# A change to a kernel

A Trainium2 kernel in raw Bass. Each change is traced through the code before it is run; then its result is given, and at the end why.

## The inputs

From the reference program:

~~~python
kernel_name = 'mk_seq_postln_d2_jaxref_r8_d6b08e'
~~~

The reference program's inputs, by name, type and shape:

~~~text
L0_attn_embedding: float32 [4, 1024, 128]
L0_attn_Wq: float32 [128, 128]
L0_attn_bq: float32 [128]
L0_attn_Wk: float32 [128, 128]
L0_attn_bk: float32 [128]
L0_attn_Wv: float32 [128, 128]
L0_attn_bv: float32 [128]
L0_attn_Wo: float32 [128, 128]
L0_attn_bo: float32 [128]
L0_ffn_wqkv: float32 [2, 128, 1536]
L0_ffn_q_scale: float32 [2, 64]
L0_ffn_k_scale: float32 [2, 64]
L0_ffn_wo: float32 [2, 512, 128]
L0_ffn_ln_g: float32 [2, 128]
L0_ffn_ln_b: float32 [2, 128]
L0_ffn_w1: float32 [2, 128, 682]
L0_ffn_b1: float32 [2, 682]
L0_ffn_w2: float32 [2, 341, 128]
L0_ffn_b2: float32 [2, 128]
L1_attn_ln_w: float32 [128]
L1_attn_ln_b: float32 [128]
L1_attn_w_q: float32 [128, 128]
L1_attn_w_kv: float32 [128, 256]
L1_attn_w_o: float32 [128, 128]
L1_attn_theta: float32 []
L1_ffn_w_gate: int32 [384, 128]
L1_ffn_w_up: int32 [384, 128]
L1_ffn_w_down: int32 [128, 384]
~~~

## The kernel

This version passes the check below. Parts that the changes do not touch are left out, as marked.

~~~python
from contextlib import ExitStack
import numpy as np
import concourse.bass as bass
from concourse import mybir
ACT = mybir.ActivationFunctionType
ALU = mybir.AluOpType
AX = mybir.AxisListType
F32 = mybir.dt.float32
BF16 = mybir.dt.bfloat16
I32 = mybir.dt.int32
P = 128
B = 4
S = 1024
D = 128
T = B * S
TILES = T // P
CH = 512
CT = CH // P
H = 16
HD = D // H
VW = 32
# ... lines 22 to 24 left out
WH = 8
WD = 64
INNER = WH * WD
WINDOW = 64
KEYS = WINDOW + P
PAIRS = WH // 2
HALF = WH // 2
HIDDEN = 341
HW = HD + 1
SQ2 = HD * HD
QUADS = HD * (HD + 1) // 2
# ... lines 36 to 41 left out
    def __init__(self, eng, sem, per, i, passed=None):
        self.eng, self.sem, self.per, self.i, self.n, self.passed = eng, sem, per, i, 0, passed
# ... lines 44 to 53 left out
class Scope:
# ... lines 55 to 59 left out
    def ps(self, name, shape, dt=F32):
        return self.ctx.enter_context(self.nc.psum_tensor(f"{self.tag}_{name}", shape, dt))
    def sem(self, name):
        handle = self.nc.alloc_semaphore(name=f"{self.tag}_{name}")
        if not self.handles:
            self.signals.callback(self.clear)
        self.handles.append(handle)
        return handle
# ... lines 68 to 80 left out
        for sem in self.sems:
            eng.wait_ge(sem, self.count)
class Kept:
    LOADS = 8 + 2 * (5 + 14) + 5 + 3
    def __init__(self, nc, ctx, early):
# ... lines 86 to 91 stand in the diff
        self.gain, self.bias = s.sb("gain", [P, 1]), s.sb("bias", [P, 1])
        self.raw = s.sb("raw", [P, 3, 3 * P], I32)
# ... lines 94 to 101 left out
        self.pos = s.sb("pos", [P, S // P])
        self.basef = s.sb("basef", [P, HD // 2])
        self.hi16 = s.sb("hi16", [P, 1], BF16)
        self.ang = s.sb("ang", [P, 4, S // P, HD // 2])
        self.trig = s.sb("trig", [P, 2, S // P, HD // 2])
        self.rt = s.sb("rt", [P, 4, S // P, HD])
        self.rope = s.sb("rope", [P, 2, S])
        self.wswap = s.sb("wswap", [P, D])
# ... lines 110 to 115 left out
        self.token_rows = s.sb("token_rows", [P, TILES, D])
        self.mixer_in = {"N": s.sb("N", [P, 2, CT, D]), "HT": s.sb("HT", [P, 2, CH]), "mhalf": s.sb("mhalf", [P, CT]),
# ... lines 118 to 123 left out
        self.wo0 = s.sb("wo0", [P, D])
        self.bo0 = s.sb("bo0", [P, D])
        self.local = [{"wqkv": s.sb(f"wqkv{n}", [P, 3 * INNER]), "wo": s.sb(f"lwo{n}", [P, PAIRS, D]),
                       "scales": s.sb(f"scales{n}", [P, 2, WD]), "tab": s.sb(f"tab{n}", [P, 4, S // P, WD])} for n in range(2)]
# ... lines 128 to 133 stand in the diff
        def bring(dst, src):
            eng.dma_start(dst, src).then_inc(self.arrived, 16)
        if share == 0:
# ... lines 137 to 143 left out
            for layer in range(2):
                k = self.local[layer]
                bring(k["wqkv"][:, :], a["L0_ffn_wqkv"][layer])
# ... lines 147 to 172 left out
    def prepare_tables(self, pool, layer):
        pool.wait_ge(self.arrived, 16 * self.LOADS)
        nc, half_d, k = self.nc, WD // 2, self.local[layer]
        for z in range(2):
            cos, sin = k["tab"][:, 2 * z, :, :], k["tab"][:, 2 * z + 1, :, :]
            g = k["scales"][:, z, :].rearrange("p (a d) -> p a d", a=1)
            nc.gpsimd.tensor_tensor(cos, cos, g.broadcast_to([P, S // P, WD]), ALU.mult).then_inc(self.ready, 1)
# ... lines 180 to 245 left out
    def spread_rows(self, pool):
        pool.wait_ge(self.rope_ready, 8)
        for z in range(2):
            one = self.rt[:, z].rearrange("p t (a d) -> p t a d", a=1)
            self.nc.gpsimd.tensor_copy(self.rows[:, z], one.broadcast_to([P, S // P, H, HD])).then_inc(self.spread, 1)
# ... lines 251 to 321 left out
    def prepare_casts(self, pool):
# ... lines 323 to 327 left out
        for e in range(2):
            nc.gpsimd.tensor_copy(self.wswap[:, e:D:2], self.wqkv[:, 1 - e:D:2]).then_inc(self.ready, 1)
# ... lines 330 to 338 left out
        last = nc.vector.bn_stats(stats[:, t, :], x[:, t, :])
# ... lines 340 to 342 left out
        last = nc.vector.bn_aggr(mv[:, t, :], stats[:, t, :])
    st.then_wait(last)
    return nc.vector.tensor_scalar(veps[:, :], mv[:, :, 1], EPS, None, ALU.add)
def phase_l0_project(nc, s, kept, a, x, wq, bq, wk, bk, wv, bv, q_parts, k_parts, v_all, zero_rows, zeros_d, operands):
# ... lines 347 to 350 left out
    with s.ctx:
        ident, bvr = kept.ident, kept.mixer_in["N"][:, 0, 0, :]
        w = {n: s.sb("w" + n, [P, D]) for n in "qkv"}
        bias = {n: s.sb("b" + n, [P, 1]) for n in "qk"}
        bqs = s.sb("bqs", [P, 1])
        X = s.sb("X", [P, 2, CT, D])
        XT = s.sb("XT", [P, 2, CH])
# ... lines 358 to 365 stand in the diff
        cleared = s.sem("cleared")
        first_in, batch_in = s.sem("first_in"), s.sem("batch_in")
# ... lines 368 to 370 left out
        made = {n: s.sem("made" + n) for n in "qkv"}
        taken = {n: s.sem("taken" + n) for n in "qkv"}
# ... lines 373 to 375 left out
        with nc.Block() as block:
            RUNS = [(0, 3), (3, 2), (5, 1)]
            def keys_of(eng, b, signal, cols=slice(0, S)):
                for part, (band, n) in enumerate(RUNS):
                    first = GROUP_ROWS * (b // GB) + band * HD
                    of_head = k_parts[part:part + 1, 0:HD, b * S + cols.start:b * S + cols.stop]
# ... lines 382 to 442 left out
            def _(pe):
# ... lines 444 to 450 left out
                def project(c):
                    pe.wait_ge(xt_ready, c + 1)
                    for n in "qk":
                        if c > 1:
                            pe.wait_ge(taken[n], c - 1)
                        nc.tensor.matmul(pM[n][c % 2][:, :], w[n][:, :], XT[:, c % 2, :], start=True, stop=True).then_inc(made[n], 1)
# ... lines 457 to 473 left out
            def _(act):
# ... lines 475 to 478 left out
                def take_turned(c):
# ... lines 480 to 482 left out
                    nc.scalar.copy(XT[:, c % 2, :], pT[c % 2][:, :]).then_inc(xt_ready, 1)
# ... lines 484 to 540 left out
class ProjectTail:
# ... lines 542 to 545 left out
        self.nc, self.kept, self.attn, self.landing, self.following = nc, kept, attn, landing, following
# ... lines 547 to 549 left out
        self.room, self.AT = kept.mixer_in, kept.mixer_in["HT"]
        self.pX, self.pY = pX, [None] * self.HALF + [pS[y // 2][:, y % 2, :] for y in range(4)]
# ... lines 552 to 555 left out
    def banks(self, slot):
        for i in range(self.HALF):
            self.pY[i] = self.pX[slot][:, :]
        return [self.pX[(slot + 1) % 3], self.pX[(slot + 2) % 3]]
# ... lines 560 to 599 left out
    def take(self, eng, copy, i, pT):
        eng.wait_ge(self.turned, i + 1)
        if i > 1:
            eng.wait_ge(self.made, i - 1)
        copy(self.AT[:, i % 2, :], pT[i % 2][:, :]).then_inc(self.at_ready, 1)
# ... lines 605 to 618 left out
    def add(self, dve, i):
# ... lines 620 to 622 left out
        self.nc.vector.tensor_tensor(x, self.pY[i].rearrange("p (t d) -> p t d", t=CT), x, ALU.add).then_inc(self.added, 1)
# ... lines 624 to 687 left out
def phase_l0_heads(nc, s, ended, kept, a, q_parts, k_parts, v_all, attn, operands, x_out_d, landing, following):
    UNITS = 2 * H
    NT = S // P
    HQ = S // 2
# ... lines 692 to 694 left out
    RING = 3
# ... lines 696 to 701 left out
    with s.ctx:
        ident = kept.ident
        Q, K, V = operands
        E = [s.sb(f"E{j}", [P, B, HQ]) for j in range(SLOTS)]
# ... lines 706 to 710 left out
        O = s.sb("O", [P, HQ])
        OS = s.sb("OS", [P, HQ])
        inv = s.sb("inv", [P, QT, B])
# ... lines 714 to 722 stand in the diff
        exped = s.sems("exped")
        summed = s.sems("summed", SLOTS)
# ... lines 725 to 752 left out
        class Banks:
            def __init__(self):
                self.at, self.last = 0, ["top"] * RING
            def take(self, kind="top"):
                slot, held = self.at % RING, self.last[-RING]
                back = RING - 1 - sum(k != "top" for k in self.last[len(self.last) - RING:])
                self.at += 1
                self.last.append(kind)
                return slot, held, back
# ... lines 762 to 767 left out
        with nc.Block() as block:
# ... lines 769 to 820 left out
            def _(pool):
# ... lines 822 to 832 left out
                nc.gpsimd.memset(ones[:, :], 1.0).then_inc(constants, 1)
# ... lines 834 to 878 left out
            def _(pe):
                banks = Banks()
# ... lines 881 to 977 left out
                pT = tail.banks(banks.at % RING)
# ... lines 979 to 988 left out
            def _(act):
                banks = Banks()
                kept.sines(act)
                load(act, 1, 1, K, k_parts, 1)
                def take_sums(n):
                    act.wait_ge(summed[LAST], (NT // SLOTS) * (n.n + 1))
                    act.wait_ge(o_turned, n.n)
                    nc.scalar.copy(O[:, :], pO[:, :]).then_inc(o_ready, 1)
                def take_neg(m):
# ... lines 998 to 1001 left out
                    nc.scalar.copy(negp[m.z][:, :], pX[slot][0:MAX_ROWS * ROWS, 0:P]).then_inc(neg_split[m.z], 1)
                def take_out(n):
# ... lines 1004 to 1006 left out
                    nc.scalar.copy(OS[:, :], pX[slot][:, :]).then_inc(o_taken, 1)
# ... lines 1008 to 1010 left out
                def unit(n, before, after, after2):
                    for g in range(NT):
                        act.wait_ge(summed[g % SLOTS], (NT // SLOTS) * n.n + g // SLOTS)
                        for k in range(2):
                            act.wait_ge(scored[k], NT * n.n + g + 1)
                            nc.scalar.activation(E[g % SLOTS][:, 2 * k:2 * k + 2, :], pS[k][:, :, :], ACT.Exp).then_inc(exped[k], 1)
# ... lines 1017 to 1032 left out
                pT = tail.banks(banks.at % RING)
# ... lines 1034 to 1036 left out
            def _(dve):
                banks = Banks()
                def top(m, q):
                    if q == 0:
                        dve.wait_ge(folded[m.z], m.h)
                    for k in range(2):
                        slot, _, _ = banks.take()
                        dve.wait_ge(crossed, TOPS * m.n + 2 * q + k + 1)
                        nc.vector.tensor_reduce(top2[m.z][:, ROW_ORDER[q], k:k + 1], pX[slot][:, :], AX.X, ALU.max).then_inc(topped, 1)
# ... lines 1046 to 1084 left out
class LocalStart:
    def __init__(self, nc, s, kept, x_pad):
        self.nc, self.kept, self.x_pad = nc, kept, x_pad
        tiles = kept.rows[:, :, :, :, :].rearrange("p z t h d -> p z t (h d)")
        self.Hs, self.HT, self.Y = tiles[:, 0, 0:4, :], tiles[:, 1, 0:3, :], tiles[:, 1, 4:6, :]
        self.h_in = s.sems("h_in", 4)
        self.turned, self.ht_ready = s.sem("turned"), s.sem("ht_ready")
# ... lines 1092 to 1099 left out
    def take(self, act, bank):
        act.wait_ge(self.turned, 1)
        self.nc.scalar.copy(self.HT[:, 0, :], bank[:, 0:P]).then_inc(self.ht_ready, 1)
# ... lines 1103 to 1108 left out
class FfnFeed:
    def __init__(self, nc, room, s, mids, first_rows, weights):
        self.nc, self.mids, self.first_rows, self.weights = nc, mids, first_rows, weights
        self.room = {n: room.sb(n, shape) for n, shape in (
            ("H", [P, 2, CT, D]), ("X0", [P, 2, CT, D]), ("X1", [P, 2, CT, D]), ("HT", [P, 2, CH]), ("mhalf", [P, CT]),
            ("stats", [P, CT, 6]), ("mv", [P, 2, 2, CT, 2]), ("veps", [P, 2, 2, CT]), ("rstd", [P, 2, 2, CT]))}
        self.h_in, self.x_in = s.sems("h_in_f"), s.sems("x_in_f")
        self.mhalf_set, self.in_step, self.stats_passed = s.sem("mhalf_set_f"), s.sem("in_step"), s.sem("stats_passed")
        self.var_in, self.rstd_in, self.h_normed, self.turned, self.ht_ready = (
            s.sem(n) for n in ("var_in", "rstd_in", "h_normed", "turned_f", "ht_ready_f"))
# ... lines 1119 to 1136 left out
    def load_x(self, sp, n):
        layer, nn = n // self.CHUNKS, n % self.CHUNKS
        for r, x in enumerate(self.residuals(layer)):
            sp.dma_start(self.room[f"X{r}"][:, n % 2], self.rows(x, nn)).then_inc(self.x_in[n % 2], 16)
    def halves(self, pool):
        self.nc.gpsimd.memset(self.room["mhalf"][:, :], -0.5).then_inc(self.mhalf_set, 1)
# ... lines 1143 to 1171 left out
def phase_layers(nc, tensors, signals, kept, start, arrived, feed, pad, into_mixer, ended):
    NT = S // P
    RING = 4
# ... lines 1175 to 1177 left out
    KT = -(-HIDDEN // P)
# ... lines 1179 to 1182 left out
    X = s.sb("X", [P, 2, D])
    Hs, HT, Y = start.Hs, start.HT, start.Y
# ... lines 1185 to 1188 left out
    C = s.sb("C", [P, 2, 2, INNER])
    N = s.sb("N", [P, 2, 2, INNER])
    V = s.sb("V", [P, 2, INNER])
    VA = s.sb("VA", [P, 2, INNER])
    QT = s.sb("QT", [P, PAIRS, P])
    KTT = s.sb("KT", [P, PAIRS, 2, 2, WINDOW])
    nb = s.sb("nb", [P, 2, WH])
    tot, rec = (s.sb(n, [P, WH]) for n in ("tot", "rec"))
    E = s.sb("E", [P, 2, PAIRS, P])
    ET = s.sb("ET", [P, 2, PAIRS, P])
    OT = s.sb("OT", [P, PAIRS, P])
    G = [s.sb(f"G{k}", [P, CH]) for k in range(KT)]
    U = [s.sb(f"U{k}", [P, 2, CH]) for k in range(KT)]
    FY = s.sb("FY", [P, 2, CT, D])
# ... lines 1203 to 1212 stand in the diff
    s = signals
    mhalf_set = s.sem("mhalf_set")
    cleared, least_set = s.sem("cleared"), s.sem("least_set")
    h_in, turned, ht_ready = start.h_in, start.turned, start.ht_ready
    x_in, stored = s.sems("x_in"), s.sems("stored")
    v_low, v_high = s.sems("v_low"), s.sems("v_high")
    (qk_made, v_made, v_ready, squared, summed, clamped, inv_ready, spun,
     added, rotated, qk_turned, q_ready, k_ready, scored, biased, weighed, ot_ready, y_made, y_ready) = (
        s.sem(n) for n in "qk_made v_made v_ready squared summed clamped inv_ready spun "
        "added rotated qk_turned q_ready k_ready scored biased weighed ot_ready y_made y_ready".split())
# ... lines 1223 to 1225 left out
        s.sem(n) for n in ("down_made", "down_taken", "var_out", "rstd_out", "shift_out", "done"))
# ... lines 1227 to 1238 left out
    class Chunk:
# ... lines 1240 to 1244 left out
        def pair(self, k):
# ... lines 1246 to 1258 left out
        before = [(m, j) for m in range(n, -1, -1) for j in range(KT - 1, -1, -1) if (m, j) < (n, k) and CHUNK[m].pair(j) == p]
# ... lines 1260 to 1263 left out
    def run(layer, n, *ops):
        for op, offset, *rest in ops:
            if 0 <= n + offset < TILES:
                op(Tile(TILES * layer + n + offset), *rest)
# ... lines 1268 to 1271 left out
    with nc.Block() as block:
        @block.sync
        def _(sp):
# ... lines 1275 to 1290 left out
            def keep_low(t):
                sp.wait_ge(v_ready, t.k + 1)
                reach(sp, weighed, t.k - 1)
                sp.dma_start(VA[0:WINDOW, t.u, :], V[0:WINDOW, t.u, :]).then_inc(v_low[t.u], 16)
            def keep_high(t):
                if t.k + 1 < ALL:
                    sp.wait_ge(v_ready, t.k + 1)
                    reach(sp, weighed, t.k)
                    sp.dma_start(VA[WINDOW:P, 1 - t.u, :], V[WINDOW:P, t.u, :]).then_inc(v_high[1 - t.u], 16)
# ... lines 1300 to 1305 left out
            def store_x(n):
                sp.wait_ge(down_taken, n + 1)
                sp.dma_start(feed.rows(pad["l0"][:, 1:1 + S, :], n), token_rows[:, n]).then_inc(x_stored[n % 2], 16)
# ... lines 1309 to 1349 left out
        def _(pe):
            def turn(t):
                if t.k == 0:
                    return
                pe.wait_ge(h_in[t.ring], 32 * (t.per(RING) + 1))
                reach(pe, ht_ready, t.k)
                if t.kk == 0:
                    n, k = [(m, j) for m in range(CHUNKS) for j in range(KT) if CHUNK[m].pair(j) == 2][-1]
                    pe.wait_ge(hid_ready, KT * n + k + 1)
                    dst = pQK[:, 0, 0:P]
                elif t.kk < 3:
                    if t.layer:
                        pe.wait_ge(feed.ht_ready, CHUNKS * t.layer)
# ... lines 1363 to 1369 left out
            def qk(t):
                pe.wait_ge(ht_ready, t.k + 1)
# ... lines 1372 to 1375 left out
            def v(t):
                reach(pe, v_ready, t.k)
                if t.kk == 0:
                    pe.wait_ge(ht_ready, t.k + 3)
                nc.tensor.matmul(pV[:, :], HT[:, t.turn, :], t.wqkv[:, 2 * INNER:3 * INNER], start=True, stop=True).then_inc(v_made, 1)
# ... lines 1381 to 1388 left out
            def score(t):
                if t.k == 0:
                    pe.wait_ge(cleared, 2)
                pe.wait_ge(q_ready, t.k + 1)
# ... lines 1393 to 1414 left out
            def weigh(t):
                for r in range(2):
                    pe.wait_ge(et_ready[r], t.k + 1)
                pe.wait_ge(ht_ready, min(t.k + 5, TILES * (t.layer + 1)))
# ... lines 1419 to 1446 left out
            def up(n, k):
                m, p, before = CHUNK[n], CHUNK[n].pair(k), last_use(n, k)
                tiles = TILES * (m.layer + 1)
                pe.wait_ge(feed.ht_ready, n + 1)
                if before:
                    pe.wait_ge(hid_ready, KT * before[0] + before[1] + 1)
# ... lines 1453 to 1458 left out
                nc.tensor.matmul(banks[p][0][0:rows, :], m.wg[:, k * P:k * P + rows], feed.room["HT"][:, m.u, :], start=True, stop=True)
                nc.tensor.matmul(banks[p][1][0:rows, :], m.wu[:, k * P:k * P + rows], feed.room["HT"][:, m.u, :], start=True, stop=True)\
                    .then_inc(made, 1)
            def down(n):
                m = CHUNK[n]
                pe.wait_ge(hid_ready, KT * (n + 1))
# ... lines 1465 to 1494 left out
            def forward(layer):
# ... lines 1496 to 1515 left out
                if following:
                    run(layer + 1, -2, (turn, 3))
                up(n + 1, 1)
                down(n)
                if following:
                    run(layer + 1, -1, (qk, 2))
                up(n + 1, 2)
                if following:
                    run(layer + 1, -1, (turn, 3), (v, 1))
                down(n + 1)
            for layer in range(LAYERS):
# ... lines 1527 to 1532 stand in the diff
                if t.k == 0:
# ... lines 1534 to 1537 left out
                src = pQK[:, 0, 0:P] if t.kk == 0 else pV[:, t.kk * P:(t.kk + 1) * P] if t.kk < 3 else pO[:, 1, :]
                nc.scalar.copy(HT[:, t.turn, :], src).then_inc(ht_ready, 1)
            def square(t):
                act.wait_ge(qk_made, t.k + 1)
                reach(act, summed, t.k)
                nc.scalar.activation(SQ[:, :, :], pQK[:, :, :], ACT.Square).then_inc(squared, 1)
            def take_q(t):
                act.wait_ge(qk_turned, t.k + 1)
                reach(act, scored, t.k)
                nc.scalar.copy(QT[:, :, :], pS[t.u][:, 0, :, :]).then_inc(q_ready, 1)
            def take_k(t):
                act.wait_ge(qk_turned, t.k + 1)
                reach(act, scored, t.k)
                nc.scalar.copy(KTT[:, :, :, t.u, :], pS[t.u][:, 1, :, :].rearrange("p a (w c) -> p a w c", w=2)).then_inc(k_ready, 1)
            def take_o(t):
                act.wait_ge(weighed, t.k + 1)
                reach(act, y_made, t.k)
                nc.scalar.copy(OT[:, :, :], pO[:, :, :]).then_inc(ot_ready, 1)
# ... lines 1556 to 1563 left out
            def take_et(t, r):
                act.wait_ge(e_turned[r], t.k + 1)
                reach(act, weighed, t.k)
                nc.scalar.copy(ET[:, r, :, :], pS[t.u][:, r, :, :]).then_inc(et_ready[r], 1)
            def gate(n, k):
                m = CHUNK[n]
                act.wait_ge(made, KT * n + k + 1)
                reach(act, hid_ready, KT * (n - 1) + k + 1 if n else 0)
                rows = width[k]
                nc.scalar.activation(G[k][0:rows, :], banks[m.pair(k)][0][0:rows, :], ACT.Gelu, bias=m.own[0:rows, k:k + 1]).then_inc(gated, 1)
# ... lines 1574 to 1595 left out
            def forward(layer):
# ... lines 1597 to 1613 left out
                if following:
                    run(layer + 1, -3, (square, 3))
                gate(n + 1, 0)
                if following:
                    run(layer + 1, -3, (take_h, 4))
# ... lines 1619 to 1621 left out
                if following:
                    run(layer + 1, -2, (square, 3))
                gate(n + 1, 2)
                if following:
                    run(layer + 1, -2, (take_h, 4))
# ... lines 1627 to 1638 stand in the diff
            nc.gpsimd.memset(VA[:, 0, :], 0.0).then_inc(cleared, 1)
            nc.gpsimd.memset(sums[:, :, 1], 1e-24).then_inc(least_set, 1)
# ... lines 1641 to 1663 left out
            def power_out(n):
# ... lines 1665 to 1667 left out
                nc.gpsimd.tensor_tensor(rstd[:, m.u], veps[:, m.u], feed.room["mhalf"][:, :], ALU.pow).then_inc(rstd_out, 1)
# ... lines 1669 to 1696 left out
        def _(dve):
# ... lines 1698 to 1719 left out
            def take_v(t):
# ... lines 1721 to 1724 left out
                nc.vector.tensor_copy(V[:, t.u, :], pV[:, :]).then_inc(v_ready, 1)
# ... lines 1726 to 1739 left out
            def add_x(t):
# ... lines 1741 to 1743 left out
                nc.vector.tensor_tensor(Y[:, t.u, :], pO[:, 0, :], X[:, t.u, :], ALU.add).then_inc(y_ready, 1)
            def feed_take(n):
# ... lines 1746 to 1748 left out
                nc.vector.tensor_scalar(feed.room["HT"][:, m.u, :], m.turned_in(), m.own[:, 2 * KT:2 * KT + 1], m.own[:, 2 * KT + 1:2 * KT + 2],
                                        ALU.mult, ALU.add).then_inc(feed.ht_ready, 1)
            def hidden(n, k):
                m, rows = CHUNK[n], width[k]
                dve.wait_ge(gated, KT * n + k + 1)
# ... lines 1754 to 1756 left out
            def add_rows(n):
# ... lines 1758 to 1763 left out
                nc.vector.tensor_tensor(dst, pY.rearrange("p (t d) -> p t d", t=CT), feed.room["X0"][:, m.u], ALU.add).then_inc(down_taken, 1)
# ... lines 1765 to 1853 left out
class IntStart:
    def __init__(self, nc, s, sems, kept, hidden):
        self.nc, self.kept, self.hidden, self.KT = nc, kept, hidden, hidden // P
        self.weights = {"wg": s.sb("wg", [P, hidden]), "wu": s.sb("wu", [P, hidden]), "wd": s.sb("wd", [P, self.KT, D])}
        self.room = {"HT": s.sb("HT", [P, 2, CH])}
        self.rows = kept.token_rows[:, :, :].rearrange("p (c t) d -> p c t d", t=CT)
        self.weights_turned, self.weights_ready, self.turned, self.ht_ready = (
            sems.sem(n) for n in ("weights_turned", "weights_ready", "turned", "ht_ready"))
# ... lines 1862 to 1866 left out
    def take_weights(self, dve, banks):
        w = self.weights
        for z, dst in enumerate((w["wg"][:, :], w["wu"][:, :], w["wd"][:, :, :].rearrange("p t d -> p (t d)"))):
            dve.wait_ge(self.weights_turned, z + 1)
            self.nc.vector.tensor_copy(dst, banks[z][:, 0:self.hidden]).then_inc(self.weights_ready, 1)
    def turn(self, pe, bank, ident, n=0):
        if n > 0:
            pe.wait_ge(self.ht_ready, n)
# ... lines 1875 to 1877 left out
    def take(self, dve, bank, n=0):
        dve.wait_ge(self.turned, n + 1)
        self.nc.vector.tensor_copy(self.room["HT"][:, n % 2, :], bank).then_inc(self.ht_ready, 1)
def phase_ffn(nc, s, start, ended, kept, weights, c, gate, hidden, ln, norm_out, by_act, x_out_d=None, arrived=None, landing=None, following=None):
    KT = -(-hidden // P)
    width = [min(P, hidden - k * P) for k in range(KT)]
    CHUNKS = T // CH
    with s.ctx:
# ... lines 1886 to 1888 left out
        HT = start.room["HT"]
        token_rows = kept.token_rows[:, :, :].rearrange("p (c t) d -> p c t d", t=CT)
        G = [s.sb(f"G{k}", [P, CH]) for k in range(KT)]
        U = [s.sb(f"U{k}", [P, 2, CH]) for k in range(KT)]
        Y = s.sb("Y", [P, 2, CT, D])
        halves = s.sb("halves", [P, CT])
# ... lines 1895 to 1904 stand in the diff
            s.sem(n) for n in ("y_made", "y_taken", "var_out", "rstd_out", "shift_out", "done"))
        out_step, out_passed, x_summed, halves_set = (s.sem(n) for n in ("out_step", "out_passed", "x_summed", "halves_set"))
# ... lines 1907 to 1909 left out
        if ln:
            TERMS = [lambda u, r=r: start.room[f"X{r}"][:, u] for r in range(1, len(start.residuals))]
            TERMS.append(lambda u: start.b2r[:, :].rearrange("p (t d) -> p t d", t=1).broadcast_to([P, CT, D]))
        def residual(n):
            return start.room["X0"][:, n % 2] if ln else token_rows[:, n]
        with nc.Block() as block:
# ... lines 1916 to 1969 left out
            def _(pe):
                if not ln:
                    pe.wait_ge(start.weights_ready, 3)
                def step(n):
# ... lines 1974 to 1982 left out
                    if live(n):
                        pe.wait_ge(ht_ready, n + 1)
# ... lines 1985 to 2003 left out
            def _(act):
                def gate_of(n, k):
# ... lines 2006 to 2009 left out
                    nc.scalar.activation(G[k][0:m, :], pG[k][0:m, :], gate, bias=bias, scale=c).then_inc(gated[k], 1)
# ... lines 2011 to 2080 left out
class MixerStart:
    def __init__(self, nc, s, kept):
# ... lines 2083 to 2088 stand in the diff
        r = self.room
        if c == 0:
# ... lines 2091 to 2096 left out
    def take_stats(self, dve, c):
        r = self.room
# ... lines 2099 to 2109 left out
    def norm(self, act, c):
        r, u = self.room, c % 2
# ... lines 2112 to 2118 left out
    def turn(self, pe, bank, c=0):
        pe.wait_ge(self.h_normed, c + 1)
        if c > 0:
            pe.wait_ge(self.ht_ready, c)
# ... lines 2123 to 2128 stand in the diff
    def gpsimd(self, pool, n):
        if n in (5, 6):
# ... lines 2131 to 2140 left out
def phase_l1_attention(nc, s, kept, start, following, ended):
    NT = S // P
    QUARTER = HD // 2
    FORMS = QUADS + HD + 1
    PH = H // 2
    CHUNKS = 2 * B
    UP = [0, 4, 2, 6, 1, 5, 3, 7]
    with s.ctx:
        ident, wqkv, wo = kept.ident, kept.wqkv, kept.wo
        X, room = start.rows, start.room
        HT, mhalf, stats, mv, veps, rstd, shift = (room[n] for n in ("HT", "mhalf", "stats", "mv", "veps", "rstd", "shift"))
        CQ, SQ, QR = (s.sb(n, [P, 2, CH]) for n in ("CQ", "SQ", "QR"))
        CK, SK = (s.sb(n, [P, 2, CT, D]) for n in ("CK", "SK"))
        VA = s.sb("VA", [P, 2, NT, PH, VW])
        FK = s.sb("FK", [P, 2, NT, H, FORMS])
        FT = s.sb("FT", [P, 2, PH, CH])
        ZT = s.sb("ZT", [P, 2, P])
        ZC = s.sb("ZC", [P, 2 * P])
        Z2 = s.sb("Z2", [P, PH, VW])
        OT = s.sb("OT", [P, 2, CH])
        rec = s.sb("rec", [P, 2, CT, PH])
# ... lines 2162 to 2175 stand in the diff
        o_made, o_turned, rec_ready, a_ready, a_turned, at_ready, y_made, y_taken = (
            s.sem(n) for n in ("o_made", "o_turned", "rec_ready", "a_ready", "a_turned", "at_ready", "y_made", "y_taken"))
# ... lines 2178 to 2187 left out
        def run(b, *ops):
            for op, j, offset, *rest in ops:
                if 0 <= b + offset < B:
                    op(Chunk(b + offset, j), *rest)
# ... lines 2192 to 2211 stand in the diff
                    nc.gpsimd.tensor_tensor(QR[:, m.u], CQ[:, m.u], SQ[:, m.u], ALU.add).then_inc(q_ready, 1)
                def add_k(m):
                    pool.wait_ge(k_spun, m.c + 1)
                    reach(pool, z_made, 2 * (m.b - 1))
                    lin = FK[:, m.b % 2, m.tiles, :, QUADS:QUADS + HD].rearrange("p t h d -> p (t h) d")
                    nc.gpsimd.tensor_tensor(lin, CK[:, m.u].rearrange("p t (h d) -> p (t h) d", h=H),
                                            SK[:, m.u].rearrange("p t (h d) -> p (t h) d", h=H), ALU.add).then_inc(k_added, 1)
                def square_k(m):
                    pool.wait_ge(k_added, m.c + 1)
                    f = FK[:, m.b % 2, m.tiles, :, :].rearrange("p t h d -> p (t h) d")
# ... lines 2222 to 2229 left out
                                                k[:, :, 4 * z + 2:4 * z + 4].rearrange("p n (a x) -> p n a x", a=1).broadcast_to([P, n, 2, 2]),
                                                ALU.mult)
# ... lines 2232 to 2237 stand in the diff
                    step(b)
                ended.release()
            @block.tensor
            def _(pe):
                def turn_h(m):
                    reach(pe, y_taken, 2 * (m.b - 1))
# ... lines 2244 to 2249 stand in the diff
                    reach(pe, a_ready, 2 * (m.c - 2))
                    for z, w in enumerate((wqkv[:, 0:D], kept.wswap[:, :])):
                        last = nc.tensor.matmul(pM[z][:, :], w, HT[:, m.u, :], start=True, stop=True)
                    last.then_inc(q_made, 1)
                def make_kv(m):
                    pe.wait_ge(ht_ready, m.c + 1)
                    reach(pe, k_spun, m.c)
                    reach(pe, v_taken, m.c)
                    for z, bank in ((1, pK), (2, pV)):
                        for t in range(CT):
                            last = nc.tensor.matmul(bank[:, t * P:(t + 1) * P], HT[:, m.u, t * P:(t + 1) * P], wqkv[:, z * D:(z + 1) * D],
                                                    start=True, stop=True)
                    last.then_inc(kv_made, 1)
                def form(m, n):
                    if n == 0:
                        pe.wait_ge(q_ready, m.c + 1)
                    reach(pe, ft_ready, PH * m.c + n - 1)
                    quarter, par = UP[n] // 2, UP[n] % 2
                    rows = slice(64 * (quarter // 2), 64 * (quarter // 2) + 64)
# ... lines 2269 to 2275 stand in the diff
                        reach(pe, z_ready, m.b)
                    for t in range(m.j * CT, (m.j + 1) * CT):
                        for g in range(2):
                            for c in range(4):
                                a = 4 * g + c
                                last = nc.tensor.matmul(pZ[VW * c:VW * c + VW, 2 * FORMS * g:2 * FORMS * (g + 1)], VA[:, m.b % 2, t, a, :],
                                                        FK[:, m.b % 2, t, 2 * a:2 * a + 2, :].rearrange("p h f -> p (h f)"),
                                                        start=(t == 0 and g == 0), stop=(t == NT - 1), skip_group_check=True)
                    last.then_inc(z_made, 1)
                def turn_z(m):
                    pe.wait_ge(zt_ready, m.b + 1)
                    for g in range(2):
                        last = nc.tensor.transpose(pZ[:, 2 * P + g * P:2 * P + (g + 1) * P], ZT[:, g, :], ident[:, :])
                    last.then_inc(z_turned, 1)
                def mix_z(m):
                    pe.wait_ge(zc_ready, m.b + 1)
                    nc.tensor.matmul(pZ[:, 0:2 * P], kept.mixer[:, :], ZC[:, :], start=True, stop=True).then_inc(z_mixed, 1)
                def read_out(m, g):
                    pe.wait_ge(ft_ready, PH * (m.c + 1))
# ... lines 2295 to 2331 left out
                pe.wait_ge(ft_ready, PH * CHUNKS)
# ... lines 2333 to 2336 left out
                following.turn(pe, pV, ident)
            @block.scalar
            def _(act):
# ... lines 2340 to 2347 left out
                def take_h(m):
                    reach(act, kv_made, m.c - 1)
                    reach(act, q_made, m.c - 1)
# ... lines 2351 to 2358 stand in the diff
                    nc.scalar.copy(v, pV[:, :].rearrange("p (n r d) -> p n r d", r=2, d=HD)).then_inc(v_taken, 1)
                def take_form(m, n):
                    act.wait_ge(formed, PH * m.c + n + 1)
                    if n == 0:
# ... lines 2363 to 2368 stand in the diff
                def take_zt(m):
                    act.wait_ge(z_turned, m.b + 1)
                    reach(act, z_mixed, m.b)
                    nc.scalar.copy(ZC[:, :], pZ[:, 2 * P:4 * P]).then_inc(zc_ready, 1)
                def take_out(m, g):
                    act.wait_ge(o_made, 2 * m.c + g + 1)
                    reach(act, o_turned, 2 * (m.c - 1) + g + 1)
                    nc.scalar.copy(OT[:, g, :], pM[0][:, :]).then_inc(ot_ready[g], 1)
                def take_a(m):
                    act.wait_ge(a_turned, m.c + 1)
                    reach(act, y_made, m.c - 1)
                    nc.scalar.copy(AT[:, m.u, :], pT[:, :]).then_inc(at_ready, 1)
                def step(b):
                    run(b, (take_h, 0, 1), (take_out, 0, 0, 0), (take_v, 0, 1), (take_h, 1, 1), (take_out, 0, 0, 1), (take_form, 0, 1, 0),
# ... lines 2383 to 2390 left out
            def _(dve):
                def stats_in(m):
# ... lines 2393 to 2399 left out
                def spin_q(m):
                    dve.wait_ge(q_made, m.c + 1)
                    reach(dve, q_ready, m.c - 1)
                    cols = slice(m.j * CH, (m.j + 1) * CH)
                    nc.vector.tensor_tensor(CQ[:, m.u], pM[0][:, :], kept.rope[:, 0, cols], ALU.mult)
                    nc.vector.tensor_tensor(SQ[:, m.u], pM[1][:, :], kept.rope[:, 1, cols], ALU.mult).then_inc(q_spun, 1)
                def spin_k(m):
                    dve.wait_ge(kv_made, m.c + 1)
                    reach(dve, k_added, m.c - 1)
                    src = pK[:, :].rearrange("p (t h d) -> p t h d", t=CT, h=H)
# ... lines 2410 to 2413 left out
                    for e in range(2):
                        last = nc.vector.tensor_tensor(sin[:, :, :, e:HD:2], src[:, :, :, 1 - e:HD:2], table(3, slice(e, HD, 2), QUARTER), ALU.mult)
# ... lines 2416 to 2422 stand in the diff
                    nc.vector.tensor_tensor(Z2[:, :, 0:2 * HW].rearrange("p a (r c) -> p a r c", r=2),
                                            pZ[:, 0:2 * P].rearrange("p (a c) -> p a c", a=PH)[:, :, 0:2 * HW].rearrange("p a (r c) -> p a r c", r=2),
                                            sees, ALU.mult).then_inc(z_ready, 1)
                def divide(m, g):
                    dve.wait_ge(o_turned, 2 * m.c + g + 1)
                    reach(dve, a_turned, m.c - 1)
                    o = pM[1][:, :].rearrange("p (t a c) -> p t a c", t=CT, c=VW)[:, :, :, 0:2 * HW].rearrange("p t a (r c) -> p t a r c", r=2)
# ... lines 2430 to 2432 left out
                    nc.vector.tensor_tensor(A[:, m.u, :, g * D // 2:(g + 1) * D // 2].rearrange("p t (a r d) -> p t a r d", r=2, d=HD),
# ... lines 2434 to 2436 left out
                def add_x(m):
                    dve.wait_ge(y_made, m.c + 1)
                    reach(dve, done, m.c - 1)
                    nc.vector.tensor_tensor(Y[:, m.u], pT[:, :].rearrange("p (t d) -> p t d", t=CT), X[:, m.c], ALU.add).then_inc(y_taken, 1)
                def shift_in_by(m):
                    start.shift_by(dve, m.c)
                def shift_out_by(m):
                    dve.wait_ge(rstd_out, m.c + 1)
                    reach(dve, done, m.c - 1)
# ... lines 2446 to 2451 stand in the diff
                        (shift_out_by, 1, 0), (take_mixed, 0, 1))
                for b in range(-1, B):
                    step(b)
                following.take_weights(dve, (pF[0], pF[1], pK))
                following.take(dve, pV[:, :])
def build(nc, a, out):
# ... lines 2458 to 2461 left out
    pad = {n: scratch(n, [B, 1 + S, D]) for n in ("xa", "m0", "l0", "m1")}
    tokens = {n: v[:, 1:1 + S, :] for n, v in pad.items()}
    with ExitStack() as ctx:
        early = ctx.enter_context(ExitStack())
        kept = Kept(nc, ctx, early)
# ... lines 2467 to 2486 left out
        with ExitStack() as rooms:
            room = Scope(nc, rooms, "w")
            feed = FfnFeed(nc, Scope(nc, rooms, "f"), layers, [pad["m0"], pad["m1"]], tokens["xa"], kept.ffn)
            into_mixer = MixerStart(nc, mixer, kept)
# ... lines 2491 to 2541 left out
~~~

## The check

Each version is built for the chip and then run in the instruction-level simulator with its race detector on. The run must end, and the outputs must be finite and agree with the reference within bounds. A version can fail by a data race, a semaphore race, a deadlock, NaN or inf, wrong values, a read of memory that it has not written, or a refusal by the build. The simulator fills memory that was never written with NaN and refuses most reads of bytes that still belong to an earlier tile.

## Change 1, to the kernel above

~~~diff
--- before.py
+++ after.py
@@ -86,6 +86,7 @@
         s = Scope(nc, ctx, "kept")
         self.nc = nc
         self.ident_in, self.arrived, self.ready = s.sem("ident_in"), s.sem("arrived"), s.sem("ready")
+        self.psum = [s.ps(f"pair{n}", [P, 2, CH]) for n in range(4)]
         self.ident = s.sb("ident", [P, P])
         self.wqkv = s.sb("wqkv", [P, 3 * D])
         self.wo = s.sb("wo", [P, D])
@@ -128,6 +129,8 @@
         self.ffn = [{"wg": s.sb(f"wg{n}", [P, HIDDEN]), "wu": s.sb(f"wu{n}", [P, HIDDEN]), "wd": s.sb(f"wd{n}", [P, 3, D]),
                      "own": s.sb(f"own{n}", [P, 8]), "b2r": s.sb(f"b2r{n}", [P, D])} for n in range(2)]
         self.rows = s.sb("rows", [P, 2, S // P, H, HD])
+    def banks(self):
+        return [pair[:, z, :] for pair in self.psum for z in range(2)]
     def load_ident(self, eng, a):
         eng.dma_start(self.ident[:, :], a["ident"]).then_inc(self.ident_in, 16)
     def load(self, eng, a, share):
@@ -358,8 +361,9 @@
         F = {n: s.sb("f" + n, [P, 2, CH]) for n in "qk"}
         R = s.sb("R", [P, CH])
         PT = {n: s.sb("pt" + n, [P, 2, 3, CH], BF16) for n in "qk"}
-        pT = [s.ps(f"pT{j}", [P, CH]) for j in range(2)]
-        pM = {n: [s.ps(f"p{n}{j}", [P, CH]) for j in range(2)] for n in "qkv"}
+        banks = kept.banks()
+        pT = banks[0:2]
+        pM = {n: banks[2 + 2 * k:4 + 2 * k] for k, n in enumerate("qkv")}
         qk_in, v_in = s.sem("qk_in"), s.sem("v_in")
         zeroed = s.sem("zeroed")
         bias_scaled = s.sem("bias_scaled")
@@ -714,9 +718,9 @@
         last_inv = s.sb("last_inv", [P, QT, B])
         ones = s.sb("ones", [P, 1])
         minus = s.sb("minus", [P, 1])
-        pS = [s.ps(f"pS{j}", [P, 2, HQ]) for j in range(2)]
-        pX = [s.ps(f"pX{j}", [P, S // 2]) for j in range(RING)]
-        pO = s.ps("pO", [P, HQ])
+        pS = [kept.psum[j][:, :, :] for j in range(2)]
+        pX = kept.banks()[4:4 + RING]
+        pO = kept.banks()[7]
         loaded = s.sems("loaded", R)
         v_ready = s.sems("v_ready", R)
         scored = s.sems("scored")
@@ -1203,10 +1207,10 @@
     stats = s.sb("stats", [P, CT, 6])
     mv = s.sb("mv", [P, 2, CT, 2])
     veps, rstd, shift = (s.sb(n, [P, 2, CT]) for n in ("veps", "rstd", "shift"))
-    pS = [s.ps(f"pS{u}", [P, 2, PAIRS, P]) for u in range(2)]
-    pQK = s.ps("pQK", [P, 2, INNER])
-    pV = s.ps("pV", [P, INNER])
-    pO = s.ps("pO", [P, PAIRS, P])
+    pS = [kept.psum[u][:, :, :].rearrange("p z (a c) -> p z a c", a=PAIRS) for u in range(2)]
+    pQK = kept.psum[2][:, :, :]
+    pV = kept.banks()[6]
+    pO = kept.banks()[7].rearrange("p (a c) -> p a c", a=PAIRS)
     banks = [[pS[u][:, z, :, :].rearrange("p a c -> p (a c)") for z in range(2)] for u in range(2)] + [[pQK[:, z, :] for z in range(2)]]
     pY = pO[:, :, :].rearrange("p a c -> p (a c)")
     token_rows = kept.token_rows[:, :, :].rearrange("p (c t) d -> p c t d", t=CT)
@@ -1527,6 +1531,7 @@
                 attention(layer)
                 forward(layer)
             into_mixer.turn(pe, banks[2][0])
+            into_mixer.first_queries(pe, (banks[0][1], banks[1][0]))
         @block.scalar
         def _(act):
             def take_h(t):
@@ -1627,12 +1632,12 @@
                 if ends:
                     into_mixer.scalar(act, CHUNKS - 1)
                     norm(n)
+                    into_mixer.take(act, banks[2][0])
                     into_mixer.scalar(act, CHUNKS)
                     norm(n + 1)
             for layer in range(LAYERS):
                 attention(layer)
                 forward(layer)
-            into_mixer.take(act, banks[2][0])
         @block.gpsimd
         def _(pool):
             nc.gpsimd.memset(KTT[:, :, 1, 1, :], 0.0).then_inc(cleared, 1)
@@ -1895,10 +1900,8 @@
         stats = s.sb("stats", [P, CT, 6])
         mv = s.sb("mv", [P, 2, CT, 2])
         veps, rstd, shift = (s.sb(n, [P, 2, CT]) for n in ("veps", "rstd", "shift"))
-        pT = s.ps("pT", [P, CH])
-        pG = [s.ps(f"pG{k}", [P, CH]) for k in range(KT)]
-        pU = [s.ps(f"pU{k}", [P, CH]) for k in range(KT)]
-        pY = s.ps("pY", [P, CH])
+        banks = kept.banks()
+        pT, pG, pU, pY = banks[0], banks[1:1 + KT], banks[4:4 + KT], banks[7]
         turned, ht_ready = start.turned, start.ht_ready
         made, gated, hid_ready = (s.sems(n, KT) for n in ("made", "gated", "hid_ready"))
         y_made, y_taken, var_out, rstd_out, shift_out, done = (
@@ -2083,6 +2086,7 @@
         self.nc, self.kept, self.room = nc, kept, kept.mixer_in
         self.rows = kept.token_rows[:, :, :].rearrange("p (c t) d -> p c t d", t=CT)
         self.halves_set, self.in_step, self.stats_passed = s.sem("halves_set"), s.sem("in_step"), s.sem("stats_passed")
+        self.q_made = s.sem("q_made")
         self.var_in, self.rstd_in, self.shift_in, self.h_normed, self.turned, self.ht_ready = (
             s.sem(n) for n in ("var_in", "rstd_in", "shift_in", "h_normed", "turned", "ht_ready"))
     def power(self, pool, c):
@@ -2123,6 +2127,11 @@
         for t in range(CT):
             last = self.nc.tensor.transpose(bank[:, t * P:(t + 1) * P], self.room["N"][:, c % 2, t, :], self.kept.ident[:, :])
         last.then_inc(self.turned, 1)
+    def first_queries(self, pe, banks):
+        pe.wait_ge(self.ht_ready, 1)
+        for z, w in enumerate((self.kept.wqkv[:, 0:D], self.kept.wswap[:, :])):
+            last = self.nc.tensor.matmul(banks[z][:, :], w, self.room["HT"][:, 0, :], start=True, stop=True)
+        last.then_inc(self.q_made, 1)
     def take(self, act, bank, c=0):
         act.wait_ge(self.turned, c + 1)
         self.nc.scalar.activation(self.room["HT"][:, c % 2, :], bank[:, :], ACT.Identity, bias=self.kept.bias[:, :], scale=self.kept.gain[:, :])            .then_inc(self.ht_ready, 1)
@@ -2162,14 +2171,12 @@
         A = s.sb("A", [P, 2, CT, D])
         AT = s.sb("AT", [P, 2, CH])
         Y = s.sb("Y", [P, 2, CT, D])
-        pT = s.ps("pT", [P, CH])
-        pM = [s.ps(f"pM{z}", [P, CH]) for z in range(2)]
-        pK, pV = s.ps("pK", [P, CH]), s.ps("pV", [P, CH])
-        pF = [s.ps(f"pF{z}", [P, CH]) for z in range(2)]
-        pZ = s.ps("pZ", [P, CH])
-        set_up = s.sem("set_up")
+        banks = kept.banks()
+        pT, pM, pK, pV, pF, pZ = banks[0], banks[1:3], banks[3], banks[4], banks[5:7], banks[7]
+        set_up, values_clear, values_set = s.sem("set_up"), s.sem("values_clear"), s.sem("values_set")
         ht_ready = start.ht_ready
-        q_made, q_spun, q_ready, formed, ft_ready = (s.sem(n) for n in ("q_made", "q_spun", "q_ready", "formed", "ft_ready"))
+        q_made = start.q_made
+        q_spun, q_ready, formed, ft_ready = (s.sem(n) for n in ("q_spun", "q_ready", "formed", "ft_ready"))
         kv_made, v_taken, k_spun, k_added, fk_ready = (s.sem(n) for n in ("kv_made", "v_taken", "k_spun", "k_added", "fk_ready"))
         z_made, zt_ready, z_turned, zc_ready, z_mixed, z_ready = (
             s.sem(n) for n in ("z_made", "zt_ready", "z_turned", "zc_ready", "z_mixed", "z_ready"))
@@ -2192,20 +2199,24 @@
         with nc.Block() as block:
             @block.gpsimd
             def _(pool):
-                nc.gpsimd.memset(ZT[:, :, :], 0.0).then_inc(set_up, 1)
-                nc.gpsimd.memset(Z2[:, :, :], 0.0).then_inc(set_up, 1)
-                nc.gpsimd.memset(VA[:, :, :, :, :], 0.0).then_inc(set_up, 1)
-                nc.gpsimd.memset(FK[:, :, :, :, FORMS - 1:FORMS], 1.0).then_inc(set_up, 1)
-                pool.wait_ge(set_up, 4)
-                for u in range(2):
+                def ready_values(u):
+                    nc.gpsimd.memset(VA[:, u], 0.0).then_inc(values_clear, 1)
+                    pool.wait_ge(values_clear, u + 1)
                     ones = VA[:, u, :, :, 0:2 * HW].rearrange("p t a (r c) -> p (t a) r c", r=2)[:, :, :, HD:HW]
-                    nc.gpsimd.memset(ones, 1.0).then_inc(set_up, 1)
+                    nc.gpsimd.memset(ones, 1.0).then_inc(values_set, 1)
+                def ready_rest():
+                    nc.gpsimd.memset(ZT[:, :, :], 0.0).then_inc(set_up, 1)
+                    nc.gpsimd.memset(Z2[:, :, :], 0.0).then_inc(set_up, 1)
+                    ready_values(1)
+                ready_values(0)
                 def power_in(m):
                     start.power(pool, m.c)
                 def power_out(m):
                     reach(pool, done, m.c - 1)
                     pool.wait_ge(var_out, m.c + 1)
                     nc.gpsimd.tensor_tensor(rstd[:, 1, m.u], veps[:, 1, m.u], mhalf[:, :], ALU.pow).then_inc(rstd_out, 1)
+                def ready_keys():
+                    nc.gpsimd.memset(FK[:, :, :, :, FORMS - 1:FORMS], 1.0).then_inc(set_up, 1)
                 def add_q(m):
                     pool.wait_ge(q_spun, m.c + 1)
                     reach(pool, formed, PH * (m.c - 1))
@@ -2232,6 +2243,12 @@
                     nc.gpsimd.tensor_tensor(f[:, :, 24:28], k[:, :, 0:HD:2], k[:, :, 1:HD:2], ALU.mult)
                     nc.gpsimd.tensor_tensor(f[:, :, 28:36], k, k, ALU.mult).then_inc(fk_ready, 1)
                 def step(b):
+                    if b < 0:
+                        run(b, (add_q, 0, 1), (power_in, 0, 2))
+                        ready_keys()
+                        run(b, (add_k, 0, 1), (square_k, 0, 1), (add_q, 1, 1), (power_in, 1, 2), (add_k, 1, 1), (square_k, 1, 1))
+                        ready_rest()
+                        return
                     run(b, (power_in, 0, 2), (add_q, 0, 1), (add_k, 0, 1), (square_k, 0, 1), (add_q, 1, 1), (power_in, 1, 2), (add_k, 1, 1),
                         (square_k, 1, 1), (power_out, 0, 0), (power_out, 1, 0))
                 for b in range(-1, B):
@@ -2244,6 +2261,8 @@
                     if m.c > 0:
                         start.turn(pe, pT, m.c)
                 def make_q(m):
+                    if m.c == 0:
+                        return
                     pe.wait_ge(ht_ready, m.c + 1)
                     reach(pe, q_spun, m.c)
                     reach(pe, ot_ready[1], m.c - 2)
@@ -2269,7 +2288,7 @@
                     nc.tensor.matmul(pF[n % 2][:, :], kept.forms[rows, quarter % 2, par, :], QR[rows, m.u, :], start=True, stop=True).then_inc(formed, 1)
                 def gather(m):
                     if m.c == 0:
-                        pe.wait_ge(set_up, 6)
+                        pe.wait_ge(set_up, 1)
                     pe.wait_ge(fk_ready, m.c + 1)
                     pe.wait_ge(v_taken, m.c + 1)
                     if m.j == 0:
@@ -2351,8 +2370,8 @@
                     if m.c > 0:
                         start.take(act, pT, m.c)
                 def take_v(m):
-                    if m.c == 0:
-                        act.wait_ge(set_up, 6)
+                    if m.j == 0 and m.b < 2:
+                        act.wait_ge(values_set, m.b + 1)
                     act.wait_ge(kv_made, m.c + 1)
                     reach(act, z_made, 2 * (m.b - 1))
                     v = VA[:, m.b % 2, m.tiles, :, 0:2 * HW].rearrange("p t a (r c) -> p (t a) r c", r=2)[:, :, :, 0:HD]
@@ -2363,6 +2382,8 @@
                         reach(act, o_made, 2 * (m.c - 1))
                     nc.scalar.activation(FT[:, m.u, UP[n], :], pF[n % 2][:, :], ACT.Square, bias=kept.mixed[:, 20:21]).then_inc(ft_ready, 1)
                 def take_z(m):
+                    if m.b == 0:
+                        act.wait_ge(set_up, 3)
                     act.wait_ge(z_made, 2 * (m.b + 1))
                     reach(act, z_turned, m.b)
                     nc.scalar.copy(ZT[:, :, 0:2 * FORMS], pZ[:, 0:4 * FORMS].rearrange("p (g f) -> p g f", g=2)).then_inc(zt_ready, 1)
@@ -2416,7 +2437,7 @@
                     last.then_inc(k_spun, 1)
                 def take_mixed(m):
                     if m.b == 0:
-                        dve.wait_ge(set_up, 6)
+                        dve.wait_ge(set_up, 3)
                     dve.wait_ge(z_mixed, m.b + 1)
                     reach(dve, o_made, 4 * m.b)
                     sees = kept.mixed[:, 18:20].rearrange("p (a r c) -> p a r c", a=1, c=1).broadcast_to([P, PH, 2, HW])
@@ -2446,6 +2467,10 @@
                     nc.vector.scalar_tensor_tensor(shift[:, 1, m.u], mv[:, 1, m.u, :, 0], -1.0, rstd[:, 1, m.u], ALU.mult, ALU.mult)\
                         .then_inc(shift_out, 1)
                 def step(b):
+                    if b < 0:
+                        run(b, (spin_q, 0, 1), (spin_k, 0, 1), (stats_in, 0, 2), (stats_in, 1, 2), (shift_in_by, 0, 2), (spin_q, 1, 1),
+                            (spin_k, 1, 1), (shift_in_by, 1, 2), (take_mixed, 0, 1))
+                        return
                     run(b, (stats_in, 0, 2), (spin_q, 0, 1), (spin_k, 0, 1), (stats_in, 1, 2), (divide, 0, 0, 0), (divide, 0, 0, 1),
                         (shift_in_by, 0, 2), (spin_q, 1, 1), (spin_k, 1, 1), (divide, 1, 0, 0), (add_x, 0, 0), (shift_in_by, 1, 2),
                         (divide, 1, 0, 1), (stats_out, 0, 0), (add_x, 1, 0), (shift_out_by, 0, 0), (stats_out, 1, 0),
~~~

### Trace

1. Hunks in order.
- `Kept` allocates `psum`, four `[P, 2, CH]` F32 tensors.
- `banks()` lists their eight halves.
- Project, heads and layers take views of these instead of their own PSUM tensors.
- Layers, PE: `first_queries` is added after `into_mixer.turn`.
- Layers, ACT: `into_mixer.take` moves between `norm(n)` and `scalar(act, CHUNKS)`.
- FFN takes slices of `banks`.
- `MixerStart` gains `q_made` and `first_queries`.
- L1 attention: PSUM views, new `values_clear` and `values_set`, `set_up` now counts 3, `q_made` comes from `start`.
- L1 pool: memsets split up, and a special `step(-1)`.
- L1 PE: `make_q` returns for chunk 0, and `gather` waits `set_up` 1.
- L1 ACT: `take_v` waits `values_set`, and `take_z` waits `set_up` 3.
- L1 DVE: `take_mixed` waits 3, and `step(-1)` is reordered.

2. PSUM space. One half is 512 × 4 = 2048 bytes, one bank, so four pairs make 8 banks, all of PSUM, held for the whole kernel. Does a phase still call `s.ps`? Project had 2+6, heads 4+3+1, layers 4+2+1+1 and L1 1+2+2+2+1. Each was already at 8 and each is replaced, and so is the FFN. Nothing printed allocates more.

3. View shapes. `pS` in layers is `[P,2,512]` rearranged to `[P,2,4,128]`, which serves `pS[t.u][:, 0, :, :]`. `pO` becomes `[P,4,128]`, which serves `pO[:, 1, :]`, and the flattening for `pY` is contiguous. `pX = kept.banks()[4:7]` has three entries of 512 columns. Heads `pS` covers banks 0-3 and `pO` bank 7, so no overlap. In the FFN, `banks[1:1+KT]`, `banks[4:4+KT]` and 7 are disjoint for KT up to 3, and KT above 3 could not have fitted before (2·KT+2 ≤ 8). With KT = 2 some FFN banks move against the old layout. FFN instructions sit in their own `nc.Block()` after L1's. The old layout also put FFN banks on L1 banks, so the same phase boundary carries it.

4. Do `first_queries` banks match the reader? `banks[0][1]` is pair 0 half 1, bank 1. `banks[1][0]` is pair 1 half 0, bank 2. L1 `pM = banks[1:3]` is banks 1 and 2, and `spin_q` multiplies `pM[0]` by cos and `pM[1]` by sin. `wqkv[:, 0:D]` goes to z=0 and `wswap` to z=1, as in `make_q`. These match. `pV` is bank 4, which is `banks[2][0]`, used by the first turn.

5. Is anyone still reading banks 1 and 2 when `first_queries` writes? Their last users are `up` outputs, read by `gate` on ACT and `hidden` on DVE. PE's last `down(n + 1)` does `pe.wait_ge(hid_ready, KT * (n + 1))` for its own index, so all hidden products are complete, and each follows its gate through `gated`. The attention scores there come earlier and `up` is already ordered after them. A bank collision between engines, which the Trainium skill's PSUM page calls a hardware error, would need another access to bank 1 or 2 here, and none is printed. DVE's remaining read is `pY`, bank 7, and ACT's is bank 4.

6. Operands of `first_queries`. `HT[:, 0, :]` is written by `take`, and `pe.wait_ge(self.ht_ready, 1)` orders it. `wswap` is written on the pool in `prepare_casts`, whose call site is left out. Could it still be in flight? `ht_ready` 1 follows h_normed, the shift, and the pool's `power` for chunk 0 in the layers phase. A call before that point on the in-order pool queue therefore precedes the wait's source. `wqkv` is an earlier load read by those same casts. No printed line contradicts this.

7. Does the moved `take` deadlock? ACT waits `turned` 1. PE reaches the turn after `down(n+1)`, which needs gates (n+1, 0..2). `gate(n + 1, 2)` precedes the `if ends` block on ACT. The turn needs `h_normed` 1. The pool handles chunks 0 and 1 at n in (5, 6); the body of `scalar` is left out, but its calls at 7 and 8 fit chunks 0 and 1. `down(n+1)` needs pY taken from n, which is DVE `add_rows(n)`. FY has two slots, so that depends on norms older than `norm(n)`. Nothing PE needs is after `take` on ACT. Closed as far as the lines print.

8. `q_made` counts. `first_queries` makes 1, and `make_q` for c = 1..7 makes 2..8. `spin_q` waits c+1: 1 at c=0, 4 at c=3, 8 at c=7. `take_h` for c=2 overwrites HT slot 0 after `reach(act, q_made, 1)` and `kv_made` 1, so `first_queries`' read and `make_kv(0)`'s read are both covered. `make_q(1)` writes banks 1 and 2 after `reach(pe, q_spun, 1)`. The semaphore lives beside `ht_ready`, in the same scope, so its lifetime spans both phases.

9. Pool setup. `ready_values(0)`: zero VA[:,0], `values_clear` 1, wait 1, ones, `values_set` 1. `ready_keys` then brings `set_up` to 1. `ready_rest` makes 2 (ZT) and 3 (Z2), then `values_clear` 2 and `values_set` 2. Can `set_up >= 1` be met by ZT instead of FK? All increments come from the pool, FK first, with add_k and square_k between, and the skill calls that queue strict FIFO. Cores may drift from each other, yet completion joins all eight.

10. Consumers. `take_v` at b=0, j=0 waits 1; at b=1, j=0 waits 2; j=1 follows on the same engine; b ≥ 2 needs none because ones persist and only columns 0:HD are rewritten. `gather` reads VA after `v_taken`, which follows those waits, and reads FK's last column after `set_up` 1 for both halves, since `ready_keys` covers both. `take_z` at b=0 waits 3 before writing ZT columns 0:90, so the zero fill cannot land later, and PE's transpose of all 128 columns comes after `zt_ready`. Z2 is guarded by 3 in `take_mixed`. No printed wait of 6 remains.

11. Order on `step(-1)`. DVE: spin_q0, spin_k0, stats 2, stats 3, shift 2, spin_q1, spin_k1, shift 3, take_mixed 0. Pool: add_q0, power 2, keys, add_k0, square0, add_q1, power 3, add_k1, square1, rest.
- shift 2 needs power 2, which needs stats 2 and add_q0, which needs spin_q0: all earlier.
- add_q1 needs spin_q1, just after shift 2.
- shift 3 needs power 3, after add_q1: fine.
- take_mixed 0 needs `set_up` 3 and z from square1, and square1 waits on spin_k1, already issued.

PE's `make_q(1)` needs `ht_ready` 2 from chunk 1, normed in the layers phase, independent of these, and `q_spun` 1 from spin_q0, issued earlier. No cycle. The filtered lists drop only offset-0 operations, which `run` would skip at b=-1 anyway.

12. Weighing. The riskiest access is `first_queries` writing banks 1 and 2 inside the layers block. It is closed by the final `hid_ready` wait in `down` and by `q_made` before `spin_q`. The second risk is the early `take` on ACT, closed by the gates preceding it. Residual doubt lies in the unprinted `scalar` body and the `prepare_casts` call site. The forecast is a pass.

Verdict before the run: it passes the check (chance of passing: 86 in 100).

### Result

The version passed the check. It also gave the right result on a Trainium2 chip.

## Why change 1 passed

A near version read memory that it had not written, or went out of bounds:

~~~text
RuntimeError: Attempt to read data for psum tensor la_pM0 (id: 21) accessed memory that's potentially conflicting with
  - w_pS0 (line 61, 
~~~

From that version to this one (the hunks that bear on the fault; 3 others are left out):

~~~diff
--- before.py
+++ after.py
@@ -87,4 +87,5 @@
         self.nc = nc
         self.ident_in, self.arrived, self.ready = s.sem("ident_in"), s.sem("arrived"), s.sem("ready")
+        self.psum = [s.ps(f"pair{n}", [P, 2, CH]) for n in range(4)]
         self.ident = s.sb("ident", [P, P])
         self.wqkv = s.sb("wqkv", [P, 3 * D])
@@ -129,4 +130,6 @@
                      "own": s.sb(f"own{n}", [P, 8]), "b2r": s.sb(f"b2r{n}", [P, D])} for n in range(2)]
         self.rows = s.sb("rows", [P, 2, S // P, H, HD])
+    def banks(self):
+        return [pair[:, z, :] for pair in self.psum for z in range(2)]
     def load_ident(self, eng, a):
         eng.dma_start(self.ident[:, :], a["ident"]).then_inc(self.ident_in, 16)
@@ -1204,8 +1208,8 @@
     mv = s.sb("mv", [P, 2, CT, 2])
     veps, rstd, shift = (s.sb(n, [P, 2, CT]) for n in ("veps", "rstd", "shift"))
-    pS = [s.ps(f"pS{u}", [P, 2, PAIRS, P]) for u in range(2)]
-    pQK = s.ps("pQK", [P, 2, INNER])
-    pV = s.ps("pV", [P, INNER])
-    pO = s.ps("pO", [P, PAIRS, P])
+    pS = [kept.psum[u][:, :, :].rearrange("p z (a c) -> p z a c", a=PAIRS) for u in range(2)]
+    pQK = kept.psum[2][:, :, :]
+    pV = kept.banks()[6]
+    pO = kept.banks()[7].rearrange("p (a c) -> p a c", a=PAIRS)
     banks = [[pS[u][:, z, :, :].rearrange("p a c -> p (a c)") for z in range(2)] for u in range(2)] + [[pQK[:, z, :] for z in range(2)]]
     pY = pO[:, :, :].rearrange("p a c -> p (a c)")
@@ -2170,9 +2172,6 @@
         AT = s.sb("AT", [P, 2, CH])
         Y = s.sb("Y", [P, 2, CT, D])
-        pT = s.ps("pT", [P, CH])
-        pM = [s.ps(f"pM{z}", [P, CH]) for z in range(2)]
-        pK, pV = s.ps("pK", [P, CH]), s.ps("pV", [P, CH])
-        pF = [s.ps(f"pF{z}", [P, CH]) for z in range(2)]
-        pZ = s.ps("pZ", [P, CH])
+        banks = kept.banks()
+        pT, pM, pK, pV, pF, pZ = banks[0], banks[1:3], banks[3], banks[4], banks[5:7], banks[7]
         set_up, values_clear, values_set = s.sem("set_up"), s.sem("values_clear"), s.sem("values_set")
         ht_ready = start.ht_ready
~~~

The easiest place to break is chunk 0's query result crossing from the layers phase to the attention phase. `first_queries` writes it through `banks[0][1]` and `banks[1][0]` before the second phase begins. `spin_q` then reads it as `pM[0]` and `pM[1]`, because `make_q` returns when `m.c == 0`.

Three things keep this right. `self.psum = [s.ps(f"pair{n}", ...)` in `Kept` holds the eight banks as tensors that outlive both phases. `banks[1:3]` selects pair 0 half 1 and pair 1 half 0, the same two halves that were written. `q_made` belongs to `start`, so the wait for 1 also spans the phases.

In the near version the layers phase wrote its own `pS` tensors and attention allocated a new `pM0`. The message says a read of `la_pM0` conflicts with `w_pS0`. The read was therefore of bytes that had been written under another tensor. The likely pair is the first `spin_q` read and the `first_queries` write. The rule comes from the check: it refuses most reads of bytes that still belong to an earlier tile. Matching bank numbers would not satisfy it. On a chip the same bytes would likely have held the right values; no chip run of the near version is shown.

The trace in hindsight. Step 4 decided it: it showed that banks 1 and 2 are written and read with the right weights. Steps 5 and 8 ordered those accesses. Step 4 matched bank numbers only, though, and no step said that the reader must use the tensor that was written, which is what the near version shows. Step 12 named the right access but closed it by waits alone. Step 6 rested on the left-out call of `prepare_casts`, and step 7 on the left-out body of `scalar`. The pass settles both for the run in the simulator, and the correct result on the chip agrees.

To carry over. When a PSUM result is produced in one phase and consumed in the next, check that both sides use views of one tensor whose lifetime covers both, besides checking the bank index and the semaphore.
